# A change to a kernel

A Trainium2 kernel in Tile. Each change is traced through the code before it is run; then its result is given, and at the end why.

## The inputs

From the reference program:

~~~python
kernel_name = 'mk_xattn_ffn_d1_seqx_r4_1a9166'
~~~

The reference program's inputs, by name, type and shape:

~~~text
x: float32 [16, 100, 256]
ctx_768: float32 [16, 361, 192]
L0_xattn_Wq: float32 [256, 1024]
L0_xattn_Wkv: float32 [192, 2048]
L0_xattn_Wproj: float32 [1024, 256]
L0_xattn_bproj: float32 [256]
L0_ffn_router_w: float32 [7, 256]
L0_ffn_routing_bias: float32 [7]
L0_ffn_sw1: float32 [704, 256]
L0_ffn_sw2: float32 [256, 704]
L0_ffn_sw3: float32 [704, 256]
L0_ffn_ew1: float32 [7, 704, 256]
L0_ffn_ew2: float32 [7, 256, 704]
L0_ffn_ew3: float32 [7, 704, 256]
~~~

## The kernel

This version passes the check below. Parts that the changes do not touch are left out, as marked.

~~~python
from collections import deque
from contextlib import ExitStack
import concourse.bass as bass
import concourse.tile as tile
from concourse import mybir
from concourse._compat import with_exitstack
from concourse.bass import ds, ts
from concourse.masks import make_identity
PE = mybir.EngineType.PE
ACT = mybir.EngineType.Activation
DVE = mybir.EngineType.DVE
SP = mybir.EngineType.SP
F32 = mybir.dt.float32
I32 = mybir.dt.int32
U32 = mybir.dt.uint32
AF = mybir.ActivationFunctionType
ALU = mybir.AluOpType
AX = mybir.AxisListType
PSUM = bass.MemoryType.PSUM
B, LQ, C = 16, 100, 256
LKV, CTX = 361, 192
H, DK = 16, 64
I, E = 704, 7
P = 128
N = B * LQ
NT = (N + P - 1) // P
LAST = N - (NT - 1) * P
NR = 3
NJ = 3
JL = LKV - (NJ - 1) * P
NB32 = NJ * P // 32
QB, QR = 4, 25
QS = 4 * QR + 7
QP = QR - 1
NCH = H * DK // P
NI = I // P
HALF = I - NI * P
GROUPS = ((0, 1, 2), (3, 4, 5), (6, 7, 8), (9, 10, 11, 12))
NS = (N - E) // P + E
NF = (N + P - 1) // P
WE = 2 * 2 * I + (NI + 1) * C
QG = 2
HG = 8
WARM = 11
EPS = 1e-5
@with_exitstack
def xattn_moe(
    ctx: ExitStack,
    tc: tile.TileContext,
    x: bass.AP,
    ctxT: bass.AP,
    wq: bass.AP,
    wk: bass.AP,
    wv: bass.AP,
    wproj: bass.AP,
    bproj: bass.AP,
    rwT: bass.AP,
    rbias: bass.AP,
    w13: bass.AP,
    w2: bass.AP,
    wex: bass.AP,
    out: bass.AP,
):
    nc = tc.nc
    def rows(t):
        return P if t < NT - 1 else LAST
    const = ctx.enter_context(tc.tile_pool(name="const", bufs=1))
    small = ctx.enter_context(tc.tile_pool(name="small", bufs=2))
    ps = ctx.enter_context(tc.tile_pool(name="ps", bufs=8, space=PSUM))
    ctx.enter_context(tc.manual_schedule(engines={PE}))
    dram = ctx.enter_context(tc.tile_pool(name="dram", bufs=1, space=bass.MemoryType.DRAM))
    acc = const.tile([P, NT, C], F32, name="acc")
    xT = const.tile([P, 2, NT * P], F32, name="xT")
    coef = const.tile([P, NT], F32, name="coef")
    ident = const.tile([P, P], F32, name="ident")
    power = const.tile([P, 4], F32, name="power")
    rank = const.tile([P, E], F32, name="rank")
    rw_sb = const.tile([P, 2, E], F32, name="rw_sb")
    rb_sb = const.tile([P, E], F32, name="rb_sb")
    bp_sb = const.tile([P, C], F32, name="bp_sb")
    onehot = const.tile([P, NT + 1, E], F32, name="onehot")
    below = const.tile([P, P], F32, name="below")
    ones = const.tile([P, P], F32, name="ones")
    steps128 = const.tile([P, NT], F32, name="steps128")
    slot_no = const.tile([1, NS], F32, name="slot_no")
    tri = const.tile([P, E, E], F32, name="tri")
    entry = const.tile([P, NT, 2], F32, name="entry")
    slots = const.tile([P, NS, 2], F32, name="slots")
    slot_token = const.tile([P, NS], U32, name="slot_token")
    empty = const.tile([P, NS, 2], F32, name="empty")
    place = const.tile([P, NT], U32, name="place")
    e_at = const.tile([1, NS + 1], I32, name="e_at")
    w13_sb = const.tile([P, 2, 2 * I], F32, name="w13_sb")
    w2_sb = const.tile([P, NI + 1, C], F32, name="w2_sb")
    xn_d = dram.tile([N, C], F32, name="xn_d")
    base_d = dram.tile([N, C], F32, name="base_d")
    slots_d = [dram.tile([NS * P, 2], F32, name=f"slots_d{i}") for i in range(3)]
    def bank():
        return ps.tile([P, 512], F32, tag="mm", name="mm")
    nc.vector.memset(ones, 1.0)
    nothing = bank()
    for _ in range(WARM):
        nc.tensor.matmul(nothing[:, :P], ones, ones, start=True, stop=True)
    nc.gpsimd.memset(acc[LAST:, NT - 1, :], 0.0)
    nc.gpsimd.memset(w2_sb[: P - HALF, NI, :], 0.0)
    def load_x(g):
        full = [t for t in g if t < NT - 1]
        t0, n = full[0], len(full)
        nc.sync.dma_start(
            acc[:, t0 : t0 + n, :],
            x[t0 * P : (t0 + n) * P, :].rearrange("(t p) c -> p t c", p=P),
        )
        if g[-1] == NT - 1:
            nc.sync.dma_start(acc[:LAST, NT - 1, :], x[(NT - 1) * P :, :])
    make_identity(nc, ident)
    nc.gpsimd.memset(power, -0.5)
    for e in range(E):
        nc.gpsimd.memset(rank[:, e : e + 1], float(E - e))
        nc.gpsimd.memset(tri[:, e, :], 0.0)
        if e:
            nc.gpsimd.memset(tri[:, e, :e], 1.0)
    for j in range(NT):
        nc.gpsimd.memset(steps128[:, j : j + 1], float(j * P))
    for j in range(NS):
        nc.gpsimd.memset(slot_no[:, j : j + 1], float(j))
    nc.gpsimd.memset(below, 1.0)
    nc.gpsimd.affine_select(below, below, [[1, P]], ALU.is_gt, 0.0, base=0, channel_multiplier=-1)
    number = place.bitcast(I32)
    nc.gpsimd.iota(number, [[P, NT]], base=0, channel_multiplier=1)
    nc.gpsimd.tensor_scalar(entry[:, :, 0], number, float(-N), None, ALU.add)
    nc.gpsimd.memset(empty, 0.0)
    nc.gpsimd.memset(onehot[:, NT, :], 0.0)
    biases = deque()
    def layer_norm(tiles, keep=False):
        n = len(tiles)
        of, xns = {}, []
        def moments(i):
            if i == 0:
                of["mv"] = small.tile([P, 4, 2], F32, name="mv")
                of["rstd"] = small.tile([P, 4], F32, name="rstd")
            st = small.tile([P, 6], F32, name="st")
            nc.vector.bn_stats(st, acc[:, tiles[i], :])
            nc.vector.bn_aggr(of["mv"][:, i, :], st)
        def roots():
            rstd = of["rstd"]
            nc.vector.tensor_scalar(rstd[:, :n], of["mv"][:, :n, 1], EPS, None, ALU.add)
            nc.gpsimd.tensor_tensor(rstd[:, :n], rstd[:, :n], power[:, :n], ALU.pow)
        def normalise(i):
            t = tiles[i]
            xn = small.tile([P, C], F32, name="xn", bufs=4)
            nc.vector.tensor_scalar(
                xn,
                acc[:, t, :],
                of["mv"][:, i, 0:1],
                of["rstd"][:, i : i + 1],
                ALU.subtract,
                ALU.mult,
            )
            if keep:
                nc.sync.dma_start(xn_d[t * P : t * P + rows(t), :], xn[: rows(t), :])
            else:
                biases.append(t)
            xns.append(xn)
        def turn():
            for i in range(0, n, 2):
                tr = bank()
                m = min(2, n - i)
                for o in range(m):
                    for k in range(2):
                        nc.tensor.transpose(
                            tr[:, ds((k * m + o) * P, P)], xns[i + o][:, ts(k, P)], ident
                        )
                nc.scalar.copy(
                    xT[:, :, ds(tiles[i] * P, m * P)],
                    tr[:, : 2 * m * P].rearrange("p (k n) -> p k n", k=2),
                )
        parts = [lambda i=i: moments(i) for i in range(n)] + [roots]
        return parts + [lambda i=i: normalise(i) for i in range(n)], turn
    def load_shared():
        nc.sync.dma_start(w13_sb, w13.rearrange("(k p) i -> p k i", p=P))
        nc.sync.dma_start(w2_sb[:, :NI, :], w2[: NI * P].rearrange("(i p) c -> p i c", p=P))
        nc.sync.dma_start(w2_sb[P - HALF :, NI, :], w2[NI * P :])
    def router(tiles):
        t0, n = tiles[0], len(tiles)
        lp = bank()[:, : 4 * E].rearrange("p (t e) -> p t e", e=E)
        for i, t in enumerate(tiles):
            for k in range(2):
                nc.tensor.matmul(
                    lp[:, i, :], xT[:, k, ts(t, P)], rw_sb[:, k, :], start=(k == 0), stop=(k == 1)
                )
        def over_experts(a):
            return a[:, :n].unsqueeze(2).to_broadcast([P, n, E])
        lg = small.tile([P, 4, E], F32, name="lg")
        pr = small.tile([P, 4, E], F32, name="pr")
        eq = small.tile([P, 4, E], F32, name="eq")
        sat = small.tile([P, 4, E], F32, name="sat")
        top = small.tile([P, 4], F32, name="top")
        tw = small.tile([P, 4], F32, name="tw")
        bias = rb_sb.unsqueeze(1).to_broadcast([P, n, E])
        nc.vector.tensor_tensor(lg[:, :n], lp[:, :n], bias, ALU.add)
        lmax = small.tile([P, 4], F32, name="lmax")
        def odds():
            nc.vector.tensor_scalar(lg[:, :n], lg[:, :n], -50.0, 50.0, ALU.max, ALU.min)
            nc.scalar.activation(pr[:, :n], lg[:, :n], AF.Exp, scale=-1.0)
            nc.vector.tensor_scalar(pr[:, :n], pr[:, :n], 1.0, None, ALU.add)
            nc.vector.reciprocal(pr[:, :n], pr[:, :n])
        def best():
            nc.vector.tensor_reduce(top[:, :n], pr[:, :n], AX.X, ALU.max)
            nc.vector.tensor_tensor(eq[:, :n], pr[:, :n], over_experts(top), ALU.is_equal)
            nc.vector.tensor_scalar(sat[:, :n], lg[:, :n], 6.0, None, ALU.is_gt)
            nc.vector.tensor_tensor(sat[:, :n], sat[:, :n], eq[:, :n], ALU.mult)
        def first():
            nc.vector.tensor_reduce(lmax[:, :n], lg[:, :n], AX.X, ALU.max)
            nc.vector.tensor_tensor(eq[:, :n], lg[:, :n], over_experts(lmax), ALU.is_equal)
            nc.vector.tensor_tensor(eq[:, :n], eq[:, :n], sat[:, :n], ALU.max)
            nc.vector.tensor_tensor(
                eq[:, :n], eq[:, :n], rank.unsqueeze(1).to_broadcast([P, n, E]), ALU.mult
            )
            nc.vector.tensor_reduce(lmax[:, :n], eq[:, :n], AX.X, ALU.max)
        def chosen():
            nc.vector.tensor_tensor(
                onehot[:, t0 : t0 + n, :], eq[:, :n], over_experts(lmax), ALU.is_equal
            )
            if tiles[-1] == NT - 1:
                nc.vector.memset(onehot[LAST:, NT - 1, :], 0.0)
        def weights():
            nc.vector.tensor_scalar(top[:, :n], top[:, :n], 1e-8, 1.0 - 1e-8, ALU.max, ALU.min)
            nc.vector.tensor_scalar(tw[:, :n], top[:, :n], 0.5, 1e-8, ALU.add, ALU.add)
            nc.vector.tensor_scalar(tw[:, :n], tw[:, :n], 0.5, 2.0, ALU.max, ALU.min)
            nc.vector.reciprocal(tw[:, :n], tw[:, :n])
            nc.vector.tensor_scalar(coef[:, t0 : t0 + n], tw[:, :n], 0.5, None, ALU.mult)
            nc.vector.tensor_tensor(
                entry[:, t0 : t0 + n, 1], top[:, :n], tw[:, :n], ALU.mult
            )
        return [odds, best, first, chosen, weights]
    def sort_tokens(small):
        rp = bank()[:, : (NT + 1) * E].rearrange("p (t e) -> p t e", e=E)
        nc.tensor.matmul(rp, below, onehot, start=True, stop=False)
        for t in range(NT):
            nc.tensor.matmul(
                rp[:, t + 1 :, :],
                ones,
                onehot[:, t : t + 1, :].to_broadcast([P, NT - t, E]),
                start=False,
                stop=(t == NT - 1),
            )
        before = small.tile([P, NT + 1, E], F32, name="before", bufs=1)
        nc.vector.tensor_copy(before, rp)
        over = small.tile([P, E, NT], F32, name="over", bufs=1)
        nc.vector.tensor_tensor(
            over,
            before[:, NT, :].unsqueeze(2).to_broadcast([P, E, NT]),
            steps128.unsqueeze(1).to_broadcast([P, E, NT]),
            ALU.is_gt,
        )
        tiles_of = small.tile([P, E], F32, name="tiles_of", bufs=1)
        nc.vector.tensor_reduce(tiles_of, over, AX.X, ALU.add)
        low = small.tile([P, E, E], F32, name="low", bufs=1)
        nc.vector.tensor_tensor(low, tri, tiles_of.unsqueeze(1).to_broadcast([P, E, E]), ALU.mult)
        first = small.tile([P, E], F32, name="first", bufs=1)
        nc.vector.tensor_reduce(first, low, AX.X, ALU.add)
        at = small.tile([P, E], F32, name="at_e", bufs=1)
        nc.vector.tensor_scalar(at, first, float(P), None, ALU.mult)
        pos = small.tile([P, NT, E], F32, name="pos", bufs=1)
        nc.vector.tensor_tensor(
            pos, before[:, :NT, :], at.unsqueeze(1).to_broadcast([P, NT, E]), ALU.add
        )
        nc.vector.tensor_tensor(pos, pos, onehot[:, :NT, :], ALU.mult)
        posf = small.tile([P, NT], F32, name="posf", bufs=1)
        nc.vector.tensor_reduce(posf, pos, AX.X, ALU.add)
        nc.vector.tensor_copy(place, posf)
        for t in range(NT):
            r = rows(t)
            nc.gpsimd.indirect_dma_start(
                out=slots_d[t % 3],
                out_offset=bass.IndirectOffsetOnAxis(ap=place[:r, t : t + 1], axis=0),
                in_=entry[:r, t, :],
                in_offset=None,
            )
        past = small.tile([1, NS, E - 1], F32, name="past", bufs=1)
        nc.vector.tensor_tensor(
            past,
            slot_no.unsqueeze(2).to_broadcast([1, NS, E - 1]),
            first[:1, 1:].unsqueeze(1).to_broadcast([1, NS, E - 1]),
            ALU.is_ge,
        )
        exp = small.tile([1, NS], F32, name="exp", bufs=1)
        nc.vector.tensor_reduce(exp, past, AX.X, ALU.add)
        nc.vector.tensor_copy(e_at[:, :NS], exp)
        more = small.tile([1, 1], F32, name="more", bufs=1)
        nc.vector.tensor_reduce(more, tiles_of[:1], AX.X, ALU.add)
        nc.vector.tensor_scalar(more, more, float(-NF), None, ALU.add)
        nc.vector.tensor_copy(e_at[:, NS:], more)
    def load_slots(small):
        parts = small.tile([P, 2, NS, 2], F32, name="parts", bufs=1)
        for i, one in enumerate(slots_d):
            nc.sync.dma_start(
                slots if i == 2 else parts[:, i], one.rearrange("(k p) two -> p k two", p=P)
            )
        for i in range(2):
            nc.gpsimd.tensor_tensor(slots, slots, parts[:, i], ALU.add)
        nc.gpsimd.tensor_scalar(slot_token, slots[:, :, 0], float(N), None, ALU.add)
    NB = max(sum(map(rows, g)) for g in GROUPS)
    def hidden(g, hT, sp, width=NB):
        n = sum(map(rows, g))
        nc.gpsimd.memset(hT[: P - HALF, NI, :n], 0.0)
        def product(to, at):
            for k in range(2):
                nc.tensor.matmul(
                    to[:, :n],
                    w13_sb[:, k, ds(at, P)],
                    xT[:, k, ds(g[0] * P, n)],
                    start=(k == 0),
                    stop=(k == 1),
                )
        def whole(i):
            pa, pb = bank(), bank()
            product(pa, i * P)
            product(pb, I + HALF + i * P)
            s = sp.tile([P, width], F32, name="s")
            nc.scalar.activation(s[:, :n], pa[:, :n], AF.Silu)
            nc.vector.tensor_tensor(hT[:, i, :n], pb[:, :n], s[:, :n], ALU.mult)
        def rest():
            pa = bank()
            product(pa, NI * P)
            s = sp.tile([P, width], F32, name="s")
            nc.scalar.activation(s[P - HALF :, :n], pa[:HALF, :n], AF.Silu)
            nc.vector.tensor_tensor(
                hT[P - HALF :, NI, :n], pa[P - HALF :, :n], s[P - HALF :, :n], ALU.mult
            )
        return [lambda i=i: whole(i) for i in range(NI)] + [rest]
    def down(g, hT):
        for i, t in enumerate(g):
            r = rows(t)
            y = bank()
            for c in range(NI + 1):
                nc.tensor.matmul(
                    y[:r, :C], hT[:, c, ds(i * P, r)], w2_sb[:, c, :], start=(c == 0), stop=(c == NI)
                )
            nc.vector.scalar_tensor_tensor(
                acc[:r, t, :], y[:r, :C], coef[:r, t : t + 1], acc[:r, t, :], ALU.mult, ALU.add
            )
            nc.sync.dma_start(base_d[t * P : t * P + r, :], acc[:r, t, :])
    with ExitStack() as attn:
        attn.enter_context(tc.manual_schedule(engines={PE, ACT, DVE, SP}))
        aw = attn.enter_context(tc.tile_pool(name="aw", bufs=1))
        ap2 = attn.enter_context(tc.tile_pool(name="ap2", bufs=2))
        NU = NCH // 2
        wq_sb = aw.tile([P, NU, 2, 2 * P], F32, name="wq_sb")
        wk_sb = aw.tile([P, NU, NR, P], F32, name="wk_sb")
        wv_sb = aw.tile([P, NR, 512], F32, name="wv_sb")
        wp_sb = aw.tile([P, NCH, C], F32, name="wp_sb")
        def load_ctx(b):
            cT = ap2.tile([P, NR, LKV], F32, name="cT")
            nc.sync.dma_start(cT, ctxT[b].rearrange("p (k n) -> p k n", k=NR))
            return cT
# ... lines 357 to 359 left out
        for u in range(0, NU, 2):
            nc.sync.dma_start(wk_sb[:, u : u + 2], wk_r[:, u : u + 2])
        load_x(GROUPS[0])
        for u in range(0, NU, 2):
            nc.sync.dma_start(wq_sb[:, u : u + 2], wq_r[:, u : u + 2])
            if u == 0:
                nc.sync.dma_start(wv_sb, wv.rearrange("p (k m) -> p k m", k=NR))
        nc.sync.dma_start(bp_sb, bproj.to_broadcast([P, C]))
        cTs[1] = load_ctx(1)
        load_x(GROUPS[1])
        def load_later(s):
            if s == 0:
                for g in GROUPS[2:]:
                    load_x(g)
                nc.sync.dma_start(wp_sb, wproj.rearrange("(m p) c -> p m c", p=P))
            if s == 2:
                nc.sync.dma_start(rb_sb, rbias.to_broadcast([P, E]))
                nc.sync.dma_start(rw_sb, rwT.rearrange("(k p) e -> p k e", p=P))
                for one in slots_d:
                    nc.sync.dma_start(one.rearrange("(k p) two -> p k two", p=P), empty)
            if s == 4:
                load_shared()
        NA = 4
        ats, qT_bufs = [], []
        for i in range(NA):
            at = aw.tile([P, 2, NJ * P], F32, name=f"at{i}")
            nc.gpsimd.memset(at[:, :, LKV:], 0.0)
            ats.append(at)
        for i in range(2):
            qT = aw.tile([P, NCH, QG * QB, 32], F32, name=f"qT{i}")
            nc.gpsimd.memset(qT, 0.0)
            qT_bufs.append(qT)
        qTs, kTs, vs, resTs = {}, {}, {}, {}
        def q_units(g):
            qT = qT_bufs[g % 2]
            qTs[g] = qT
            def unit(u):
                pq = bank()[:, : 2 * QG * LQ].rearrange("p (o n) -> p o n", o=2)
                for o in range(2):
                    for k in range(2):
                        nc.tensor.matmul(
                            pq[:, o, :],
                            wq_sb[:, u, k, ts(o, P)],
                            xT[:, k, ts(g, QG * LQ)],
                            start=(k == 0),
                            stop=(k == 1),
                        )
                nc.vector.tensor_scalar(
                    qT[:, 2 * u : 2 * u + 2, :, :QR],
                    pq.rearrange("p o (i n) -> p o i n", n=QR),
                    DK**-0.5,
                    None,
                    ALU.mult,
                )
            return [lambda u=u: unit(u) for u in range(NU)]
        def pair(operands, height, width):
            to = bank(), bank()
            for k in range(NR):
                for o in range(2):
                    nc.tensor.matmul(
                        to[o][:height, :width],
                        *operands(o, k),
                        start=(k == 0),
                        stop=(k == NR - 1),
                    )
            return to
        def keys_in(j):
            return P if j < NJ - 1 else JL
        def key_pairs(b):
            cT = cTs[b]
            halves = []
            kTs[b] = halves
            def keys(u):
                def operands(o, k):
                    r = ts(o, P // 2)
                    return wk_sb[r, u, k, :], cT[r, k, :LKV]
                if u % 2 == 0:
                    halves.append(ap2.tile([P, 4, LKV], F32, name="kT", bufs=3))
                kT = halves[u // 2]
                to = pair(operands, P, LKV)
                def put():
                    c = 2 * (u % 2)
                    nc.scalar.copy(kT[:, c, :], to[0][:, :LKV])
                    one = nc.scalar.copy if u % 2 else nc.vector.tensor_copy
                    one(kT[:, c + 1, :], to[1][:, :LKV])
                return put
            return [lambda u=u: keys(u) for u in range(NU)]
        def value_pairs(b):
            cT = cTs.pop(b)
            v = ap2.tile([P, NJ, H * DK], F32, name="v")
            vs[b] = v
            def values_of(j):
                n = keys_in(j)
                def operands(o, k):
                    r = ts(o, P // 2)
                    return cT[r, k, ds(j * P, n)], wv_sb[r, k, :]
                to = pair(operands, n, 512)
                def put():
                    nc.scalar.copy(v[:n, j, :512], to[0][:n, :])
                    one = nc.vector.tensor_copy if j == 1 else nc.scalar.copy
                    one(v[:n, j, 512:], to[1][:n, :])
                return put
            return [lambda j=j: values_of(j) for j in range(NJ)]
        def scores(b, c):
# ... lines 464 to 473 left out
            nm = ap2.tile([P, 2], F32, name="nm", bufs=HG)
            sums = ap2.tile([P, 2], F32, name="sums", bufs=HG)
            at = ats[c % NA]
            def exponentials():
                for o in range(2):
                    nc.vector.tensor_reduce(
                        nm[:, o : o + 1], sc[o][:, :LKV], AX.X, ALU.max, negate=True
                    )
                    nc.scalar.activation(
                        at[:, o, :LKV],
                        sc[o][:, :LKV],
                        AF.Exp,
                        bias=nm[:, o : o + 1],
                        accum_out=sums[:, o : o + 1],
                    )
            def turning(tb):
                nc.vector.reciprocal(at[:, :, LKV], sums)
                i = c % (HG // 2)
                for o in range(2):
                    nc.vector.transpose(
                        tb[:, :, :, o, i * QR : i * QR + 32].rearrange("p j k n -> p k j n"),
                        at[:, o, :].rearrange("p (k j n) -> p k j n", j=4, n=32),
                    )
            return exponentials, turning
        def new_blocks():
            return ap2.tile([P, 4, NJ, 2, QS], F32, name="tb")
        def moved(tb):
            aT = ap2.tile([P, QB, NJ, 2, QS], F32, name="aT", bufs=1)
            row = dram.tile([QB, 2, HG // 2 * QR], F32, name="row", bufs=2)
# ... lines 503 to 511 left out
            over = ap2.tile([P, QB, HG // 2, QR], F32, name="over")
# ... lines 513 to 518 left out
        def values(b, g, aT, over):
# ... lines 520 to 534 left out
            for t in range(b * LQ // P, ((b + 1) * LQ - 1) // P + 1):
                i0 = max(0, t * P - b * LQ) // QR
                i1 = (min(LQ, (t + 1) * P - b * LQ) + QR - 1) // QR
                if t not in resTs:
                    resTs[t] = ap2.tile([P, NCH, QP + P + QP], F32, name="resT")
                to = resTs[t][:, ts(g, n2), ds(QP + b * LQ + i0 * QR - t * P, (i1 - i0) * QR)]
                nc.vector.tensor_tensor(
                    to.rearrange("p c (i n) -> p c i n", n=QR),
                    blocks[:, :, i0:i1, :],
                    over[:, i0:i1].rearrange("p i c n -> p c i n"),
                    ALU.mult,
                )
        def project(t):
            r = rows(t)
            resT = resTs.pop(t)
            pp = bank()
            for c in range(NCH):
                nc.tensor.matmul(
                    pp[:r, :C], resT[:, c, QP : QP + r], wp_sb[:, c, :], start=(c == 0), stop=(c == NCH - 1)
                )
            nc.vector.tensor_tensor(acc[:r, t, :], pp[:r, :C], acc[:r, t, :], ALU.add)
        fillers, norms = deque(), deque()
        def normalised(g, keep=False):
            parts, turn = layer_norm(g, keep)
            norms.extend(parts)
            norms.append(lambda: fillers.append(turn))
            if keep:
                norms.append(lambda: fillers.append(lambda: norms.extend(router(g))))
        def finished(b):
            def one(t):
                project(t)
                for g in GROUPS[:-1]:
                    if t == g[-1]:
                        normalised(g, keep=True)
            for t in range(NT):
                if b * LQ < min((t + 1) * P, N) <= (b + 1) * LQ:
                    fillers.append(lambda t=t: one(t))
        def part():
            if norms:
                norms.popleft()()
        def after_values():
            if biases:
                t = biases.popleft()
                nc.gpsimd.tensor_tensor(acc[:, t, :], acc[:, t, :], bp_sb, ALU.add)
        puts = deque()
        def product(pairs):
            puts.append(pairs.pop(0)())
            if len(puts) > 1:
                puts.popleft()()
        pairs = key_pairs(0)
        product(pairs)
        product(pairs)
        parts, turn_first = layer_norm(GROUPS[0])
        for one in parts:
            one()
        product(pairs)
        product(pairs)
        turn_first()
        for g in GROUPS[1:]:
            normalised(g)
        qs = q_units(0)
        for _ in range(2):
            qs.pop(0)()
        NG = H // HG
        n2 = HG // 2
        steps = [(b, g) for b in range(B) for g in range(NG)]
        held = None
        for s, (b, g) in enumerate(steps):
            if g == 0:
                pairs = value_pairs(b)
                if 0 < b < B - 1:
                    cTs[b + 1] = load_ctx(b + 1)
            elif b + 1 < B:
                pairs = key_pairs(b + 1)
                if (b + 1) % QG == 0:
                    qs = q_units((b + 1) // QG)
            else:
                hT0 = ap2.tile([P, NJ, H * DK], F32, name="v")
                hT0 = hT0.rearrange("p j n -> p (j n)")[:, : (NI + 1) * 3 * P]
                hT0 = hT0.rearrange("p (i n) -> p i n", i=NI + 1)
                first = hidden(GROUPS[0], hT0, ap2, 3 * P)
                pairs = [lambda: first.pop(0)() or (lambda: None) for _ in range(n2)]
            tb = new_blocks()
            turning = None
            for i in range(n2):
                exponentials, then = scores(b, g * n2 + i)
                if puts:
                    puts.popleft()()
                exponentials()
                if turning:
                    turning(tb)
                    part()
                turning = then
                if pairs:
                    puts.append(pairs.pop(0)())
            if puts:
                puts.popleft()()
            if s and fillers:
                fillers.popleft()()
            for _ in range(min(2, len(qs))):
                qs.pop(0)()
            turning(tb)
            part()
# ... lines 638 to 644 left out
            load_later(s)
        while first:
            first.pop(0)()
        while norms or fillers:
            part()
            if fillers:
                fillers.popleft()()
        down(GROUPS[0][:2], hT0)
        values(b1, g1, *held)
        down(GROUPS[0][2:], hT0[:, :, 2 * P :])
        finished(b1)
        while fillers:
            fillers.popleft()()
    ew = ctx.enter_context(tc.tile_pool(name="ew", bufs=1))
    xp = ctx.enter_context(tc.tile_pool(name="xp", bufs=2))
    sp = ctx.enter_context(tc.tile_pool(name="sp", bufs=3))
    NW = 4
    wexs = [ew.tile([P, WE], F32, name=f"wex{i}") for i in range(NW)]
    hTs = [ew.tile([P, NI + 1, P], F32, name=f"hgT{i}") for i in range(2)]
    for hT in hTs:
        nc.gpsimd.memset(hT[HALF:, NI, :], 0.0)
    def fetch(k):
        e = nc.sync.value_load(e_at[:, k : k + 1], min_val=0, max_val=E - 1)
        nc.sync.dma_start(wexs[k % NW], wex[ds(e, 1)].rearrange("o p w -> (o p) w"))
    NX = 4
    xgs, bgs = [], []
    for i in range(NX):
        xgs.append(ew.tile([P, C], F32, name=f"xg{i}"))
        bgs.append(ew.tile([P, C], F32, name=f"bg{i}"))
        nc.gpsimd.memset(xgs[i], 0.0)
        nc.gpsimd.memset(bgs[i], 0.0)
    with tc.tile_pool(name="hs", bufs=1) as hs:
        def run_hidden(g):
            n = sum(map(rows, g))
            hT = hs.tile([P, NI + 1, n], F32, name=f"hT{n}")
            for piece in hidden(g, hT, sp):
                piece()
            return hT
        parts, turn_last = layer_norm(GROUPS[-1], keep=True)
        for one in parts:
            one()
        hT = run_hidden(GROUPS[1])
        turn_last()
        down(GROUPS[1][:1], hT)
        for one in router(GROUPS[-1]):
            one()
        down(GROUPS[1][1:], hT[:, :, P:])
        sort_tokens(hs)
        for k in range(NW - 1):
            fetch(k)
        last_two = [run_hidden(g) for g in GROUPS[2:]]
        load_slots(hs)
        for g, hT in zip(GROUPS[2:], last_two):
            down(g, hT)
    hp = ctx.enter_context(tc.tile_pool(name="hp", bufs=2))
    def index(k):
        return bass.IndirectOffsetOnAxis(ap=slot_token[:, k : k + 1], axis=0)
    def gather(k):
        xg, bg = xgs[k % NX], bgs[k % NX]
        for to, of in ((xg, xn_d), (bg, base_d)):
            nc.gpsimd.indirect_dma_start(
                out=to,
                out_offset=None,
                in_=of,
                in_offset=index(k),
                bounds_check=N - 1,
                oob_is_err=False,
            )
    def turn(k):
        tr = bank()
        for j in range(2):
            nc.tensor.transpose(tr[:, ts(j, P)], xgs[k % NX][:, ts(j, P)], ident)
        xgT = xp.tile([P, 2, P], F32, name="xgT")
        nc.scalar.copy(xgT.rearrange("p k n -> p (k n)"), tr[:, : 2 * P])
        return xgT
    def products(to, xgT, w, units):
        for o, u in enumerate(units):
            for j in range(2):
                nc.tensor.matmul(
                    to[:, ts(o, P)],
                    w[:, ds(j * 2 * I + u, P)],
                    xgT[:, j, :],
                    start=(j == 0),
                    stop=(j == 1),
                )
    def finish(k, hT, bg):
        w = wexs[k % NW]
        y = bank()
        for c in range(NI + 1):
            nc.tensor.matmul(
                y[:, :C], hT[:, c, :], w[:, ds(4 * I + c * C, C)], start=(c == 0), stop=(c == NI)
            )
        o = hp.tile([P, C], F32, name="o")
        nc.vector.scalar_tensor_tensor(o, y[:, :C], slots[:, k, 1:2], bg, ALU.mult, ALU.add)
        nc.gpsimd.indirect_dma_start(
            out=out,
            out_offset=index(k),
            in_=o,
            in_offset=None,
            bounds_check=N - 1,
            oob_is_err=False,
        )
    def run(k, state, tiles):
        xgT, last = state
        w, hT = wexs[k % NW], hTs[k % 2]
        pa, pb, pc = bank(), bank(), bank()
        n = (NI - 1) * P
        products(pa, xgT, w, [i * P for i in range(NI - 1)])
        products(pb, xgT, w, [I + HALF + i * P for i in range(NI - 1)])
        s = sp.tile([P, n], F32, name="sg")
        nc.scalar.activation(s, pa[:, :n], AF.Silu)
        nc.vector.tensor_tensor(
            hT[:, : NI - 1, :].rearrange("p i n -> p (i n)"), pb[:, :n], s, ALU.mult
        )
        if k + 2 < tiles:
            gather(k + 2)
        ahead = turn(k + 1) if k + 1 < tiles else None
        products(pc, xgT, w, [NI * P - P, NI * P, 2 * I - P])
        s = sp.tile([P, 2 * P], F32, name="sh")
        nc.scalar.activation(s[:, :P], pc[:, :P], AF.Silu)
        nc.scalar.activation(s[:HALF, P:], pc[P - HALF :, ts(1, P)], AF.Silu)
        nc.vector.tensor_tensor(hT[:, NI - 1, :], pc[:, ts(2, P)], s[:, :P], ALU.mult)
        nc.vector.tensor_tensor(hT[:HALF, NI, :], pc[:HALF, ts(1, P)], s[:HALF, P:], ALU.mult)
        if last is not None:
            finish(*last)
        if k + NW - 1 < tiles:
            fetch(k + NW - 1)
        return ahead, (k, hT, bgs[k % NX])
    n = nc.values_load(e_at[:, NS:], min_val=0, max_val=NS - NF)
    gather(0)
    gather(1)
    state = turn(0), None
    for k in range(NF - 1):
        state = run(k, state, NS)
    for extra in tc.Switch(n, NS - NF + 1):
        then = state
        for k in range(NF - 1, NF + extra):
            then = run(k, then, NF + extra)
        finish(*then[1])
def kernel(**inputs):
# ... lines 785 to 790 left out
    w2 = np.concatenate([a["sw2"][None], a["ew2"]]).transpose(0, 2, 1)
# ... lines 792 to 795 left out
    first, rest = np.s_[:, :, : NI * P], np.s_[:, :, NI * P :]
# ... lines 797 to 817 left out
    args = [
        nc.dram_tensor(k, v.shape, mybir.dt.from_np(v.dtype), kind="ExternalInput").ap()
        for k, v in arrays.items()
    ]
    args.append(nc.dram_tensor("out_x", (N, C), F32, kind="ExternalOutput").ap())
# ... lines 823 to 827 left out
~~~

## The check

Each version is built for the chip and then run in the instruction-level simulator with its race detector on. The run must end, and the outputs must be finite and agree with the reference within bounds. A version can fail by a data race, a semaphore race, a deadlock, NaN or inf, wrong values, a read of memory that it has not written, or a refusal by the build. The simulator fills memory that was never written with NaN and refuses most reads of bytes that still belong to an earlier tile. Tile gives a tile its slot at its first write; tiles of one tag take their slots in the order in which the code first writes them, while other ready work may be reordered; a deadlock over slots is found when the kernel is built. The race detector takes semaphore waits and drains, with what follows from them, as order. Queue order serves between TensorE's matmuls and transposes, except in the row-tile case below; on another engine it does not order a compute instruction's write after an earlier compute instruction's read, whatever the distance. It also counts as data races, when nothing orders them, two engines on one PSUM bank and 32-partition quadrant, reads included; two matmuls from different row tiles of one tiling mode into one bank and quadrant; and two Pool instructions in which different Q7 cores both read or both write the same 16 partitions, the cores being counted from each operand's start partition. A wait on an engine's compute instruction covers its earlier compute instructions. Most reads of SBUF or PSUM bytes last written under another tensor's name are refused, padding included.

## Change 1, to the kernel above

~~~diff
--- before.py
+++ after.py
@@ -42,6 +42,8 @@
 QG = 2
 HG = 8
 WARM = 11
+ZERO = 8
+SAME = 3
 EPS = 1e-5
 @with_exitstack
 def xattn_moe(
@@ -78,23 +80,23 @@
     rw_sb = const.tile([P, 2, E], F32, name="rw_sb")
     rb_sb = const.tile([P, E], F32, name="rb_sb")
     bp_sb = const.tile([P, C], F32, name="bp_sb")
-    onehot = const.tile([P, NT + 1, E], F32, name="onehot")
+    onehot = const.tile([P, NT, E], F32, name="onehot")
     below = const.tile([P, P], F32, name="below")
     ones = const.tile([P, P], F32, name="ones")
-    steps128 = const.tile([P, NT], F32, name="steps128")
+    steps128 = const.tile([P, NS + 1], F32, name="steps128")
+    column = const.tile([P, P], F32, name="column")
+    sums_a = const.tile([P, ZERO + NT + 1, E], F32, name="sums_a")
+    sums_b = const.tile([P, ZERO + NT + 1, E], F32, name="sums_b")
     slot_no = const.tile([1, NS], F32, name="slot_no")
     tri = const.tile([P, E, E], F32, name="tri")
     entry = const.tile([P, NT, 2], F32, name="entry")
     slots = const.tile([P, NS, 2], F32, name="slots")
     slot_token = const.tile([P, NS], U32, name="slot_token")
-    empty = const.tile([P, NS, 2], F32, name="empty")
-    place = const.tile([P, NT], U32, name="place")
     e_at = const.tile([1, NS + 1], I32, name="e_at")
     w13_sb = const.tile([P, 2, 2 * I], F32, name="w13_sb")
     w2_sb = const.tile([P, NI + 1, C], F32, name="w2_sb")
     xn_d = dram.tile([N, C], F32, name="xn_d")
     base_d = dram.tile([N, C], F32, name="base_d")
-    slots_d = [dram.tile([NS * P, 2], F32, name=f"slots_d{i}") for i in range(3)]
     def bank():
         return ps.tile([P, 512], F32, tag="mm", name="mm")
     nc.vector.memset(ones, 1.0)
@@ -119,17 +121,19 @@
         nc.gpsimd.memset(tri[:, e, :], 0.0)
         if e:
             nc.gpsimd.memset(tri[:, e, :e], 1.0)
-    for j in range(NT):
+    for j in range(NS + 1):
         nc.gpsimd.memset(steps128[:, j : j + 1], float(j * P))
+    for one in (sums_a, sums_b):
+        nc.gpsimd.memset(one, 0.0)
     for j in range(NS):
         nc.gpsimd.memset(slot_no[:, j : j + 1], float(j))
     nc.gpsimd.memset(below, 1.0)
     nc.gpsimd.affine_select(below, below, [[1, P]], ALU.is_gt, 0.0, base=0, channel_multiplier=-1)
-    number = place.bitcast(I32)
-    nc.gpsimd.iota(number, [[P, NT]], base=0, channel_multiplier=1)
-    nc.gpsimd.tensor_scalar(entry[:, :, 0], number, float(-N), None, ALU.add)
-    nc.gpsimd.memset(empty, 0.0)
-    nc.gpsimd.memset(onehot[:, NT, :], 0.0)
+    number = small.tile([P, P], I32, name="number", bufs=1)
+    nc.gpsimd.iota(number, [[1, P]], base=0, channel_multiplier=0)
+    nc.gpsimd.tensor_copy(column, number)
+    nc.gpsimd.iota(number[:, :NT], [[P, NT]], base=0, channel_multiplier=1)
+    nc.gpsimd.tensor_scalar(entry[:, :, 0], number[:, :NT], float(-N), None, ALU.add)
     biases = deque()
     def layer_norm(tiles, keep=False):
         n = len(tiles)
@@ -176,10 +180,16 @@
                 )
         parts = [lambda i=i: moments(i) for i in range(n)] + [roots]
         return parts + [lambda i=i: normalise(i) for i in range(n)], turn
-    def load_shared():
-        nc.sync.dma_start(w13_sb, w13.rearrange("(k p) i -> p k i", p=P))
-        nc.sync.dma_start(w2_sb[:, :NI, :], w2[: NI * P].rearrange("(i p) c -> p i c", p=P))
-        nc.sync.dma_start(w2_sb[P - HALF :, NI, :], w2[NI * P :])
+    def load_shared(i):
+        if i < 4:
+            k, o = i // 2, ds(i % 2 * I, I)
+            nc.sync.dma_start(w13_sb[:, k, o], w13[ts(k, P), o])
+        elif i == 4:
+            nc.sync.dma_start(w2_sb[:, :3, :], w2[: 3 * P].rearrange("(i p) c -> p i c", p=P))
+        else:
+            r = w2[3 * P : NI * P].rearrange("(i p) c -> p i c", p=P)
+            nc.sync.dma_start(w2_sb[:, 3:NI, :], r)
+            nc.sync.dma_start(w2_sb[P - HALF :, NI, :], w2[NI * P :])
     def router(tiles):
         t0, n = tiles[0], len(tiles)
         lp = bank()[:, : 4 * E].rearrange("p (t e) -> p t e", e=E)
@@ -232,25 +242,25 @@
             nc.vector.tensor_tensor(
                 entry[:, t0 : t0 + n, 1], top[:, :n], tw[:, :n], ALU.mult
             )
+            if tiles[-1] == NT - 1:
+                nc.vector.memset(entry[LAST:, NT - 1, :], 0.0)
         return [odds, best, first, chosen, weights]
     def sort_tokens(small):
-        rp = bank()[:, : (NT + 1) * E].rearrange("p (t e) -> p t e", e=E)
-        nc.tensor.matmul(rp, below, onehot, start=True, stop=False)
-        for t in range(NT):
-            nc.tensor.matmul(
-                rp[:, t + 1 :, :],
-                ones,
-                onehot[:, t : t + 1, :].to_broadcast([P, NT - t, E]),
-                start=False,
-                stop=(t == NT - 1),
+        rp = bank()[:, : 2 * NT * E].rearrange("p (o t e) -> p o t e", o=2, e=E)
+        nc.tensor.matmul(rp[:, 0], below, onehot, start=True, stop=True)
+        nc.tensor.matmul(rp[:, 1], ones, onehot, start=True, stop=True)
+        nc.vector.tensor_copy(sums_a[:, ZERO + 1 :, :], rp[:, 1])
+        of, to = sums_a, sums_b
+        for d in (1, 2, 4, 8):
+            nc.vector.tensor_tensor(
+                to[:, ZERO:, :], of[:, ZERO:, :], of[:, ZERO - d : ZERO - d + NT + 1, :], ALU.add
             )
-        before = small.tile([P, NT + 1, E], F32, name="before", bufs=1)
-        nc.vector.tensor_copy(before, rp)
+            of, to = to, of
         over = small.tile([P, E, NT], F32, name="over", bufs=1)
         nc.vector.tensor_tensor(
             over,
-            before[:, NT, :].unsqueeze(2).to_broadcast([P, E, NT]),
-            steps128.unsqueeze(1).to_broadcast([P, E, NT]),
+            of[:, ZERO + NT, :].unsqueeze(2).to_broadcast([P, E, NT]),
+            steps128[:, :NT].unsqueeze(1).to_broadcast([P, E, NT]),
             ALU.is_gt,
         )
         tiles_of = small.tile([P, E], F32, name="tiles_of", bufs=1)
@@ -259,24 +269,6 @@
         nc.vector.tensor_tensor(low, tri, tiles_of.unsqueeze(1).to_broadcast([P, E, E]), ALU.mult)
         first = small.tile([P, E], F32, name="first", bufs=1)
         nc.vector.tensor_reduce(first, low, AX.X, ALU.add)
-        at = small.tile([P, E], F32, name="at_e", bufs=1)
-        nc.vector.tensor_scalar(at, first, float(P), None, ALU.mult)
-        pos = small.tile([P, NT, E], F32, name="pos", bufs=1)
-        nc.vector.tensor_tensor(
-            pos, before[:, :NT, :], at.unsqueeze(1).to_broadcast([P, NT, E]), ALU.add
-        )
-        nc.vector.tensor_tensor(pos, pos, onehot[:, :NT, :], ALU.mult)
-        posf = small.tile([P, NT], F32, name="posf", bufs=1)
-        nc.vector.tensor_reduce(posf, pos, AX.X, ALU.add)
-        nc.vector.tensor_copy(place, posf)
-        for t in range(NT):
-            r = rows(t)
-            nc.gpsimd.indirect_dma_start(
-                out=slots_d[t % 3],
-                out_offset=bass.IndirectOffsetOnAxis(ap=place[:r, t : t + 1], axis=0),
-                in_=entry[:r, t, :],
-                in_offset=None,
-            )
         past = small.tile([1, NS, E - 1], F32, name="past", bufs=1)
         nc.vector.tensor_tensor(
             past,
@@ -291,17 +283,57 @@
         nc.vector.tensor_reduce(more, tiles_of[:1], AX.X, ALU.add)
         nc.vector.tensor_scalar(more, more, float(-NF), None, ALU.add)
         nc.vector.tensor_copy(e_at[:, NS:], more)
-    def load_slots(small):
-        parts = small.tile([P, 2, NS, 2], F32, name="parts", bufs=1)
-        for i, one in enumerate(slots_d):
-            nc.sync.dma_start(
-                slots if i == 2 else parts[:, i], one.rearrange("(k p) two -> p k two", p=P)
-            )
-        for i in range(2):
-            nc.gpsimd.tensor_tensor(slots, slots, parts[:, i], ALU.add)
-        nc.gpsimd.tensor_scalar(slot_token, slots[:, :, 0], float(N), None, ALU.add)
+        at = small.tile([P, E], F32, name="at_e", bufs=1)
+        nc.vector.tensor_scalar(at, first, float(P), None, ALU.mult)
+        pos = small.tile([P, NT, E], F32, name="pos", bufs=1)
+        nc.vector.tensor_tensor(
+            pos, of[:, ZERO : ZERO + NT, :], at.unsqueeze(1).to_broadcast([P, NT, E]), ALU.add
+        )
+        nc.vector.tensor_tensor(pos, pos, rp[:, 0], ALU.add)
+        nc.vector.tensor_tensor(pos, pos, onehot, ALU.mult)
+        posf = small.tile([P, NT], F32, name="posf", bufs=1)
+        nc.vector.tensor_reduce(posf, pos, AX.X, ALU.add)
+        begun = small.tile([P, NT, NS + 1], F32, name="begun", bufs=1)
+        nc.vector.tensor_tensor(
+            begun,
+            posf.unsqueeze(2).to_broadcast([P, NT, NS + 1]),
+            steps128.unsqueeze(1).to_broadcast([P, NT, NS + 1]),
+            ALU.is_ge,
+        )
+        inside = small.tile([P, NT], F32, name="inside", bufs=1)
+        nc.vector.tensor_reduce(inside, begun[:, :, 1:], AX.X, ALU.add)
+        nc.vector.scalar_tensor_tensor(inside, inside, float(-P), posf, ALU.mult, ALU.add)
+        own = small.tile([P, NT, NS], F32, name="own", bufs=1)
+        nc.vector.tensor_tensor(own, begun[:, :, :NS], begun[:, :, 1:], ALU.subtract)
+        put = small.tile([P, NT, NS, 2], F32, name="put", bufs=1)
+        nc.vector.tensor_tensor(
+            put,
+            own.unsqueeze(3).to_broadcast([P, NT, NS, 2]),
+            entry.unsqueeze(2).to_broadcast([P, NT, NS, 2]),
+            ALU.mult,
+        )
+        where = small.tile([P, NT, P], F32, name="where", bufs=1)
+        nc.vector.tensor_tensor(
+            where,
+            column.unsqueeze(1).to_broadcast([P, NT, P]),
+            inside.unsqueeze(2).to_broadcast([P, NT, P]),
+            ALU.is_equal,
+        )
+        def fill():
+            sl = bank()[:, : NS * 2]
+            for t in range(NT):
+                nc.tensor.matmul(
+                    sl,
+                    where[:, t, :],
+                    put[:, t].rearrange("p k two -> p (k two)"),
+                    start=(t == 0),
+                    stop=(t == NT - 1),
+                )
+            nc.vector.tensor_copy(slots.rearrange("p k two -> p (k two)"), sl)
+            nc.vector.tensor_scalar(slot_token, slots[:, :, 0], float(N), None, ALU.add)
+        return fill
     NB = max(sum(map(rows, g)) for g in GROUPS)
-    def hidden(g, hT, sp, width=NB):
+    def hidden(g, hT, sp, width=NB, same_table=0):
         n = sum(map(rows, g))
         nc.gpsimd.memset(hT[: P - HALF, NI, :n], 0.0)
         def product(to, at):
@@ -318,6 +350,15 @@
             product(pa, i * P)
             product(pb, I + HALF + i * P)
             s = sp.tile([P, width], F32, name="s")
+            if i < same_table:
+                nc.scalar.activation(s[:, :n], pa[:, :n], AF.Tanh, scale=0.5)
+                nc.vector.scalar_tensor_tensor(
+                    s[:, :n], s[:, :n], 1.0, pa[:, :n], ALU.add, ALU.mult
+                )
+                nc.vector.scalar_tensor_tensor(
+                    hT[:, i, :n], s[:, :n], 0.5, pb[:, :n], ALU.mult, ALU.mult
+                )
+                return
             nc.scalar.activation(s[:, :n], pa[:, :n], AF.Silu)
             nc.vector.tensor_tensor(hT[:, i, :n], pb[:, :n], s[:, :n], ALU.mult)
         def rest():
@@ -368,17 +409,20 @@
         cTs[1] = load_ctx(1)
         load_x(GROUPS[1])
         def load_later(s):
-            if s == 0:
-                for g in GROUPS[2:]:
-                    load_x(g)
-                nc.sync.dma_start(wp_sb, wproj.rearrange("(m p) c -> p m c", p=P))
-            if s == 2:
+            if s < 2:
+                m = ts(s, NCH // 2)
+                nc.sync.dma_start(
+                    wp_sb[:, m], wproj.rearrange("(m p) c -> p m c", p=P)[:, m]
+                )
+            if s == 3:
                 nc.sync.dma_start(rb_sb, rbias.to_broadcast([P, E]))
                 nc.sync.dma_start(rw_sb, rwT.rearrange("(k p) e -> p k e", p=P))
-                for one in slots_d:
-                    nc.sync.dma_start(one.rearrange("(k p) two -> p k two", p=P), empty)
-            if s == 4:
-                load_shared()
+            if s == 4 or s == 8:
+                g = GROUPS[s // 4 + 1]
+                load_x(g)
+                normalised(g)
+            if 10 <= s < 16:
+                load_shared(s - 10)
         NA = 4
         ats, qT_bufs = [], []
         for i in range(NA):
@@ -590,8 +634,7 @@
         product(pairs)
         product(pairs)
         turn_first()
-        for g in GROUPS[1:]:
-            normalised(g)
+        normalised(GROUPS[1])
         qs = q_units(0)
         for _ in range(2):
             qs.pop(0)()
@@ -602,18 +645,22 @@
         for s, (b, g) in enumerate(steps):
             if g == 0:
                 pairs = value_pairs(b)
+                if s == 0:
+                    kept = [pairs.pop()]
                 if 0 < b < B - 1:
                     cTs[b + 1] = load_ctx(b + 1)
             elif b + 1 < B:
                 pairs = key_pairs(b + 1)
+                if s == 1:
+                    pairs = kept + pairs
                 if (b + 1) % QG == 0:
                     qs = q_units((b + 1) // QG)
             else:
                 hT0 = ap2.tile([P, NJ, H * DK], F32, name="v")
                 hT0 = hT0.rearrange("p j n -> p (j n)")[:, : (NI + 1) * 3 * P]
                 hT0 = hT0.rearrange("p (i n) -> p i n", i=NI + 1)
-                first = hidden(GROUPS[0], hT0, ap2, 3 * P)
-                pairs = [lambda: first.pop(0)() or (lambda: None) for _ in range(n2)]
+                first = hidden(GROUPS[0], hT0, ap2, 3 * P, SAME)
+                pairs = [lambda: first.pop(0)() or (lambda: None) for _ in range(SAME)]
             tb = new_blocks()
             turning = None
             for i in range(n2):
@@ -627,6 +674,8 @@
                 turning = then
                 if pairs:
                     puts.append(pairs.pop(0)())
+            while pairs:
+                product(pairs)
             if puts:
                 puts.popleft()()
             if s and fillers:
@@ -673,6 +722,17 @@
         bgs.append(ew.tile([P, C], F32, name=f"bg{i}"))
         nc.gpsimd.memset(xgs[i], 0.0)
         nc.gpsimd.memset(bgs[i], 0.0)
+    def index(k):
+        return bass.IndirectOffsetOnAxis(ap=slot_token[:, k : k + 1], axis=0)
+    def gather_into(to, of, k):
+        nc.gpsimd.indirect_dma_start(
+            out=to[k % NX],
+            out_offset=None,
+            in_=of,
+            in_offset=index(k),
+            bounds_check=N - 1,
+            oob_is_err=False,
+        )
     with tc.tile_pool(name="hs", bufs=1) as hs:
         def run_hidden(g):
             n = sum(map(rows, g))
@@ -689,27 +749,17 @@
         for one in router(GROUPS[-1]):
             one()
         down(GROUPS[1][1:], hT[:, :, P:])
-        sort_tokens(hs)
-        for k in range(NW - 1):
+        fill = sort_tokens(hs)
+        for k in range(NW):
             fetch(k)
-        last_two = [run_hidden(g) for g in GROUPS[2:]]
-        load_slots(hs)
-        for g, hT in zip(GROUPS[2:], last_two):
-            down(g, hT)
+        hT2 = run_hidden(GROUPS[2])
+        fill()
+        for k in range(2):
+            gather_into(xgs, xn_d, k)
+        hT3 = run_hidden(GROUPS[3])
+        down(GROUPS[2], hT2)
+        down(GROUPS[3], hT3)
     hp = ctx.enter_context(tc.tile_pool(name="hp", bufs=2))
-    def index(k):
-        return bass.IndirectOffsetOnAxis(ap=slot_token[:, k : k + 1], axis=0)
-    def gather(k):
-        xg, bg = xgs[k % NX], bgs[k % NX]
-        for to, of in ((xg, xn_d), (bg, base_d)):
-            nc.gpsimd.indirect_dma_start(
-                out=to,
-                out_offset=None,
-                in_=of,
-                in_offset=index(k),
-                bounds_check=N - 1,
-                oob_is_err=False,
-            )
     def turn(k):
         tr = bank()
         for j in range(2):
@@ -757,7 +807,8 @@
             hT[:, : NI - 1, :].rearrange("p i n -> p (i n)"), pb[:, :n], s, ALU.mult
         )
         if k + 2 < tiles:
-            gather(k + 2)
+            gather_into(xgs, xn_d, k + 2)
+            gather_into(bgs, base_d, k + 2)
         ahead = turn(k + 1) if k + 1 < tiles else None
         products(pc, xgT, w, [NI * P - P, NI * P, 2 * I - P])
         s = sp.tile([P, 2 * P], F32, name="sh")
@@ -767,12 +818,12 @@
         nc.vector.tensor_tensor(hT[:HALF, NI, :], pc[:HALF, ts(1, P)], s[:HALF, P:], ALU.mult)
         if last is not None:
             finish(*last)
-        if k + NW - 1 < tiles:
+        if k and k + NW - 1 < tiles:
             fetch(k + NW - 1)
         return ahead, (k, hT, bgs[k % NX])
     n = nc.values_load(e_at[:, NS:], min_val=0, max_val=NS - NF)
-    gather(0)
-    gather(1)
+    for k in range(2):
+        gather_into(bgs, base_d, k)
     state = turn(0), None
     for k in range(NF - 1):
         state = run(k, state, NS)
~~~

### Trace

1. Hunks in order.
- `ZERO = 8`, `SAME = 3`.
- `onehot` loses slot NT; `steps128` grows to NS+1; new `column`, `sums_a`, `sums_b`; `empty`, `place`, `slots_d` go.
- Pool setup: `sums_*` zeroed, `number` [P,P] I32 gets two iotas.
- `load_shared(i)` in six pieces.
- `weights`: memset of `entry[LAST:, NT-1, :]`.
- `sort_tokens`: two matmuls in one bank, prefix sum on VectorE, new tiles `begun`, `inside`, `own`, `put`, `where` in pool `hs`; `fill` builds `slots` by matmul.
- `hidden`: Tanh form for `i < same_table`.
- `load_later`: `wp_sb` at s=0,1; router weights at s=3; GROUPS[2], [3] loaded and normalised at s=4, 8; shared weights at s=10..15.
- Step loop: one value pair moves from s=0 to s=1; leftover pairs drained.
- Tail: four fetches, earlier `xn_d` gathers, `fetch` skipped at k=0.

Constants: NT=13, LAST=64, NI=5, HALF=64, NF=13, NS=1593//128+7=19.

2. Setup. `column[p, j] = j` is copied from `number` before the second iota overwrites columns 0..12; these are ordinary accesses of one tile, tracked by Tile. All operands start at partition 0, so each Q7 core keeps its own 16 partitions. `entry[:, :, 0] = t*128+p-N` as before.

3. Two groups in bank `rp`. `rp[:, 0]` is columns 0..90, `rp[:, 1]` columns 91..181. Does the second `start=True` harm the first? The Trainium skill, "PSUM — Partial Sum Buffer", states that the flag clears written-bits and leaves the data. Neither group accumulates afterwards, so both results stand. Both readers are VectorE, each with one PSUM input. `onehot` is written for all 13 tiles by `chosen`.

4. Prefix sum. `sums_a` has 22 slots; the copy fills 9..21 with the per-tile counts, slot 8 stays 0. d=1 writes `sums_b[8:22]` from `sums_a[8:22]` and `[7:21]`; d=2 writes `sums_a`; d=4 `sums_b`; d=8 `sums_a`, reading `sums_b[0:14]`. Slots 0..7 are never overwritten, and no output overlaps its inputs. The window covers 16 slots, at least the 14 needed. After four swaps `of` is `sums_a`: slot 8+t holds the count of tiles before t, slot 21 the total. Adding `rp[:, 0]` restores the old `before`.

5. Slot table. For posf=300: `begun` is 1 for k=0,1,2; the sum over k≥1 is 2; `inside` = 300−256 = 44; `own` is 1 at k=2 only. The largest position is below 19·128 = `steps128[19]`, so `own` has exactly one 1. Padding rows 64..127 of tile 12 have posf=0 and would land in slot (0,0); the new memset makes their `entry` zero, after the write of `entry[..., 1]` in the same function. `fill` gives `sl[q, k] = Σ where·put` over 38 columns, one nonzero term per slot. Empty slots get 0, `slot_token` = N, skipped by `bounds_check=N-1`. Tokens up to 1600 are exact in fp32.

6. Tanh form: (tanh(x/2)+1)·x·0.5·pb = silu(x)·pb. Each `scalar_tensor_tensor` has one PSUM input. The VectorE read of `pa` needs `s`, which the ScalarE read of `pa` writes, so the two engines are not on that bank together. At s=31 three lambdas pop `whole(0..2)`; `while first` runs `whole(3)`, `whole(4)`, `rest`.

7. Weight loads. `load_shared` 0..3 cover k=0,1 × both halves of 2I; 4 and 5 cover chunks 0..2, 3..4 and the half chunk. First use is at s=31. `wp_sb` is complete at s=1; the first `project` follows batch 1's values (step 3 or later).

8. Later normalisation. The queue `norms` drains four parts per step (three in the loop, one after). GROUPS[1] has 8 entries: drained at s=0,1. Tile 0..2 finish with b=1,2,3; values lag one step (`held`), so `normalised(G0, keep)` is queued near s=8/9.
- GROUPS[2], queued at the end of s=4: 8 entries drain at s=5,6, the turn runs as a filler at s=7 or 8. First reader of tile 6 (rows from 768): `q_units(3)`, rows 600..799, made at s=11. In time.
- GROUPS[3], queued at the end of s=8: 10 entries. If it precedes G0-keep it drains at s=9..11 and turns by about s=12. If G0-keep (9 entries) is ahead, it drains by about s=13, and fillers hold `one(3)`, the router lambda and the turn at one per step, so by about s=15..16. First reader of tile 9 (rows from 1152): `q_units(5)`, rows 1000..1199, at s=19. In time either way.
- Bias adds follow each `normalise`; `project(6)` comes after b=8, far later. The call of `after_values` is in lines left out.
- `rw_sb` at s=3 precedes the first router, after s=9.

9. Moved value pair. At s=0 `kept` takes j=2. At s=1 `pairs` = [value j=2, keys 0..3]; the loop pops four, `while pairs` runs keys 3, and `product` plus `if puts` drain both puts. `cT(0)` is read until s=1; `load_ctx(2)` at s=2 takes its slot afterwards. Is `v[:, 2]` written before `values(0, 0)`? That call sits in left-out lines 638 to 644; the tail `values(b1, g1, *held)` after the loop shows the one-step lag, which puts it after s=1's i=1 put. Banks: keys-2 and keys-3 pairs are briefly live together, 4 of 8. `kT` bufs=3: batch 1's second half takes the slot of batch 0's first half, last read at s=0.

10. Fetch and gathers. `fetch(0..3)` fill four distinct `wexs`. `run(0)` skips; `run(1)` calls `finish(0)` then `fetch(4)` into `wexs[0]`; `run(k)` continues likewise. No tile is missed. `xn_d` is fully written once `layer_norm(GROUPS[-1], keep=True)` has run, before `fill`. `base_d` gathers 0,1 follow the last `down`. `rp` is released before `fill` takes a bank. `hT2` (tag hT384) reuses the slot after `down(GROUPS[1])`; `hT3` has tag hT448.

11. SBUF in the `hs` phase, bytes per partition.
- const: acc 13312, xT 13312, w13 11264, w2 6144, four [P,P] tiles 2048, bp 1024, sums 1232, small tables about 1600: about 50000.
- small: xn 4096, number 512, rest about 1600: 6200.
- ew: 4·4352·4 = 69632, hTs 6144, xg/bg 8192: 83968.
- xp 2048; sp 3·(1792+2048+1024) = 14592.
- hs: 9216+10752, where 6656, put 1976, begun 1040, own 988, rest about 1600: 32200.
Total about 189000, against roughly 212000 usable. In the attention phase growth is column 512, number 512, sums 1232, less about 200 removed. Printed tiles (aw about 55000, ap2 about 95000 with tb 2·10272, aT 10272, v 24576, kT 17328, cT 8664, resT 11264, s 3072) give about 207000 with const and small, which is close to the limit.

12. Weighing. No printed line gives a fault. The open risks are attention-phase space after about 2 KiB growth, and the placement of `values(0,0)`. The riskiest new access is padding rows adding into slot (0,0) in `fill`, closed by `nc.vector.memset(entry[LAST:, NT - 1, :], 0.0)`. A pass is forecast, with a refusal for space as the next candidate.

Verdict before the run: it passes the check (chance of passing: 66 in 100).

### Result

The version deadlocked.

~~~text
DeadlockException: Deadlock detected!
Tile resT_1493 (needed by I-1494, InstTensorTensor from kernel.py::585) is waiting for a slot of tag 'resT' (without tag= or offset=, a tile's tag is its name) of pool 'ap2' (bufs=2); all of that tag's slots are held by resT_1183, resT_863.
Tile mm_1556 (needed by I-1558, InstMatmult from kernel.py::463) is waiting for a slot of tag 'mm' (without tag= or offset=, a tile's tag is its name) of pool 'ps' (bufs=8); all of that tag's slots are held by mm_1467, mm_1522, mm_1523, mm_1532, mm_1533, mm_1540, mm_1541, mm_1555.
If the tiles on a line above must be live at the same time, raise bufs= for their tag or give some of them another tag.
  line 874, in kernel: with tile.TileContext(nc) as tc:
~~~

## Trying a fix

The message says `resT_1493` waits for a slot of `resT` (bufs=2), both held; the full `mm` tag, with eight banks held, is likely knock-on. A `resT` slot is freed by `project(t)`, a filler, and a step pops one filler. With `values` lagging one step, and its left-out call likely after the pop, tiles 1, 2 and 3 start at s=3, 5 and 7, and `one(1)` joins the fillers at the end of s=6. `normalised(g)` at s=4 queues eight parts: four drain at s=5, four at s=6, the last pushing GROUPS[2]'s turn before `one(1)`. So s=7 pops the turn, and tile 3 needs a slot before `project(1)`. A repair must keep projections ahead of turns; a third `resT` would cost 11264 bytes of scarce space.

~~~diff
--- before.py
+++ after.py
@@ -613,5 +613,5 @@
             for t in range(NT):
                 if b * LQ < min((t + 1) * P, N) <= (b + 1) * LQ:
-                    fillers.append(lambda t=t: one(t))
+                    fillers.appendleft(lambda t=t: one(t))
         def part():
             if norms:
~~~

Projections now go first: `one(1)` at s=7, GROUPS[2]'s turn at s=8, before its reader at s=11. GROUPS[3] turns at s=11, before s=19; each later third `resT` follows its `project`. The four `xn` slots suffice: turns at 8, 11, 14, 20 and 28 precede the next group's normalisation. After the loop tiles 12 and 11 swap order, harmlessly. Attention-phase space and races in the unreached tail remain the risks. Chance of passing: 77 in 100.

The patched version passed the check.

The run confirms that popping projections first cures the deadlock; the patch was not run on a chip. It gives up GROUPS[2]'s turn at s=7. The lag of `values` was a guess. "would cost 11264 bytes" is false: two slots take that, a third 5632. "must keep projections ahead of turns" is too strong: by the same count, a second pop beside `if s and fillers:` would also reach `one(1)` at s=7.

## Why change 1 failed

In a manual schedule each listed engine keeps the written order, so an instruction that waits for a slot holds back all that its engine runs later. The code that frees the slot must stand earlier or need none of what is held back. Here `project(1)` stands later, and PE, by the `mm` line, waits for a bank before it gets there. The rule is read from `tc.manual_schedule(engines={PE, ACT, DVE, SP})` and the message. Before the change all plain turns were queued ahead of the loop: four parts a step let them leave `fillers` at s=2, 4 and 6, while projections, on the same lag, took s=5, 7 and 9.

On a chip. The build stops while the instructions are being ordered, so no program exists and nothing reaches a chip.

The trace in hindsight. Step 8 went wrong. It saw the shared queue: "fillers hold `one(3)`, the router lambda and the turn at one per step", and of the turns asked only whether `xT` was ready for `q_units`, closing with "In time either way." It assumed that a delayed filler costs only time; no step asked what a delayed `one(t)` holds. A step-by-step table of `fillers` against live `resT` tiles, on step 8's own lag of `values`, would have shown a third tile requested early. Step 11 counted `resT` for bytes only. Its attention-phase sum is also low: the printed `aw` tiles take 57344 bytes, not "about 55000", and its list for `ap2` omits `over`, 3200 bytes in two slots. The space risk of step 12 is not what the message reports; the patched version has the same tiles and passes. Step 12's "No printed line gives a fault" repeats the miss of step 8. The exact place of the calls of `finished` and `values` in a step is in left-out lines.

To carry over. When a change moves work into a queue drained at a fixed rate under a manual schedule, list per step what else waits in that queue and which pool slots those items release. Count live tiles of each such tag against `bufs` at every new allocation.
